# A change to a kernel

A Trainium2 kernel in raw Bass. Each change is traced through the code before it is run; then its result is given, and at the end why.

## The inputs

From the reference program:

~~~python
kernel_name = 'mk_lm_tower_d2_tok_ids512_r4_522131'
~~~

The reference program's inputs, by name, type and shape:

~~~text
x: int32 [64, 256]
L0_tok_weight: float32 [8000, 128]
L0_attn_Wqkv: float32 [384, 128]
L0_attn_temperature: float32 [8, 1, 1]
L0_attn_Wproj: float32 [128, 128]
L0_attn_bproj: float32 [128]
L0_ffn_W_router: float32 [128, 32]
L0_ffn_b_router: float32 [32]
L0_ffn_W_up: float32 [8, 128, 341]
L0_ffn_b_up: float32 [8, 341]
L0_ffn_W_down: float32 [32, 341, 128]
L0_ffn_b_down: float32 [32, 128]
L1_attn_Wq: float32 [128, 1024]
L1_attn_Wk: float32 [128, 1024]
L1_attn_Wv: float32 [128, 1024]
L1_attn_Wo: float32 [1024, 128]
L1_attn_bo: float32 [128]
L1_ffn_gate_w: float32 [128, 8]
L1_ffn_gate_b: float32 [8]
L1_ffn_w1: float32 [8, 128, 256]
L1_ffn_b1: float32 [8, 256]
L1_ffn_w2: float32 [8, 256, 128]
L1_ffn_b2: float32 [8, 128]
~~~

## The kernel

This version passes the check below. Parts that the changes do not touch are left out, as marked.

~~~python
from contextlib import ExitStack
import concourse.bass as bass
from concourse import mybir
F32 = mybir.dt.float32
F16 = mybir.dt.float16
F32R = mybir.dt.float32r
BF16 = mybir.dt.bfloat16
U32 = mybir.dt.uint32
U16 = mybir.dt.uint16
I32 = mybir.dt.int32
ALU = mybir.AluOpType
ACT = mybir.ActivationFunctionType
AX = mybir.AxisListType
P = 128
C = 128
NTOK = 64 * 256
NT = NTOK // P
TG = 4
NG = NT // TG
# ... lines 20 to 22 left out
CAP = NTOK // E0
FF = 341
FCH = (128, 128, FF - 256)
ROW = C + E0
H1 = 8
# ... lines 28 to 34 stand in the diff
AREAS = [E1 * (r + UT) for r in REGS]
BASES = [sum(AREAS[:k]) for k in range(NK)]
NUNS = [2 * TG * (g1 - g0) + E1 for g0, g1 in PORTS]
# ... lines 38 to 59 stand in the diff
    def __init__(self, eng, sem, base=0):
        self.eng, self.sem, self.base, self.n = eng, sem, base, 0
    def done(self, ins):
# ... lines 63 to 66 left out
def lm_tower(nc, x, L0_tok_weight, L0_attn_Wqkv, L0_attn_temperature, L0_attn_Wproj, L0_attn_bproj,
# ... lines 68 to 70 left out
    with ExitStack() as ctx:
        def sb(name, shape, dt=F32):
            return ctx.enter_context(nc.sbuf_tensor(name, shape, dt))
        def sem(name):
            return ctx.enter_context(nc.semaphore(name))
        bank = [ctx.enter_context(nc.psum_tensor(f"bank{n}", [P, 512], F32)) for n in range(8)]
        hbuf = nc.dram_tensor("hbuf", (NTOK, C), F32).ap()
        xrow = nc.dram_tensor("xrow", (NTOK, ROW), F32).ap()
        h3buf = nc.dram_tensor("h3buf", (NTOK, C), F32).ap()
# ... lines 80 to 82 left out
        spread_rows = nc.dram_tensor("spread_rows", (sum(AREAS), XW), F32).ap()
        bundle = nc.dram_tensor("bundle", (E1, P, WB), F32).ap()
# ... lines 85 to 141 left out
        before = sb("before", [P, P])
# ... lines 143 to 235 left out
        ends = sb("ends", [1, NK, E1], U32)
        ui = sb("ui", [P, NK], I32)
        uf = sb("uf", [P, NK])
        row0f = sb("row0f", [P, NK, E1])
# ... lines 240 to 245 left out
        unit_x = sb("unit_x", [P, NK], U32)
        unit_r = sb("unit_r", [P, NK], U32)
        pcf = pc[:].rearrange("p e t -> p (e t)")
        b2s = pcf[:, 3072:4096].rearrange("p (x c) -> p x c", x=E1)
        xu = kb[:, 2592:2592 + XR * XW].rearrange("p (u c) -> p u c", u=XR)
# ... lines 251 to 254 left out
        yw = pcf[:, 1024:1280].rearrange("p (u c) -> p u c", u=2)
        yu = pcf[:, 1280:1792].rearrange("p (u c) -> p u c", u=YR)
        vof = vo_place[:].rearrange("p k n -> p (k n)")
# ... lines 258 to 266 stand in the diff
        res = pcf[:, 3072:4096].rearrange("p (q j c) -> p q j c", q=2, j=TG)
        with ExitStack() as early:
            def sbe(name, shape):
                return early.enter_context(nc.sbuf_tensor(name, shape, F32))
# ... lines 271 to 359 left out
        g_ready = sem("g_ready")
        vo_mm = sem("vo_mm")
        vo_ready = sem("vo_ready")
        s_mm = sem("s_mm")
        max_ready = sem("max_ready")
        exp_ready = sem("exp_ready")
# ... lines 366 to 368 left out
        prT_ready = sem("prT_ready")
        head_mm = sem("head_mm")
        h3_ready = sem("h3_ready")
        h3_out = [sem(f"h3_out{p}") for p in range(2)]
        NB = NTOK // (2 * P)
        GBANK, VBANK, SBANK, TBANK, OBANK = 0, 2, (3, 4), 5, 1
        S_LAG, N_LAG, T_LAG, O_LAG = 1, 2, 4, 5
        PRN = 5
        def there(u, count=NB * H1):
            return not isinstance(u, int) or 0 <= u < count
# ... lines 379 to 385 left out
        lg4_ready = sem("lg4_ready")
# ... lines 387 to 390 left out
        rank_read = sem("rank_read")
# ... lines 392 to 396 left out
        table_ready = sem("table_ready")
        xu_in = [sem(f"xu_in{q}") for q in range(WR)]
# ... lines 399 to 405 stand in the diff
        yw_ready = sem("yw_ready")
        upu_mm = sem("upu_mm")
        hTu_ready = sem("hTu_ready")
        yu_ready = sem("yu_ready")
        z_out = [sem(f"z_out{q}") for q in range(YR)]
        z_in = [sem(f"z_in{p}") for p in range(2)]
        res_step = sem("res_step")
        res_ready = sem("res_ready")
# ... lines 414 to 426 stand in the diff
            return bank[7] if c < INSIDE else bank[(7, 5)[(c - INSIDE) % 2]]
        def free_at(c):
            return c if c <= INSIDE else c - 1
# ... lines 430 to 434 left out
        DTOK = NG * P - ATOK
        PIECES = ((0, 640), (640, 2048), (2048, DTOK))
# ... lines 437 to 447 stand in the diff
            for v in range(1, NP // 2 - 1):
                for w in range(2):
# ... lines 450 to 456 left out
        def _(sp):
# ... lines 458 to 473 left out
            def store_rows(g, p):
                sp.wait_ge(p_ready, g + 1)
                sp.dma_start(xrow_g[bass.ds(g, 1)].rearrange("a p j c -> (a p) j c"), xr[:, p]).then_inc(stored_x[p], 16)
            def one(v, w):
# ... lines 478 to 481 left out
                for p in range(2):
                    g = 2 * i + p
                    sp.wait_ge(h1_ready, g + 1)
                    sp.dma_start(hbuf_g[bass.ds(g, 1)].rearrange("a p j c -> (a p) j c"), h1[:, p]).then_inc(stored[p], 16)
# ... lines 486 to 491 left out
            def load_up(u, p):
                sp.dma_start(wup[:, p], L0_ffn_W_up[bass.ds(u, 1)].rearrange("a h f -> (a h) f")).then_inc(wup_in[p], 16)
            def load_down(e, p):
# ... lines 495 to 497 left out
                sp.dma_start(wdn[FCH[2]:FCH[2] + 1, p, 2], L0_ffn_b_down[bass.ds(e, 1)]).then_inc(wdn_in[p], 16)
# ... lines 499 to 510 left out
            def load_h2(n, p):
                sp.dma_start(hx[:, p], hbuf_b[bass.ds(n, 1)].rearrange("a p j c -> (a p) j c")).then_inc(h2_in[p], 16)
# ... lines 513 to 519 left out
            sp.wait_ge(consts4, 10 + 3 * NK)
# ... lines 521 to 523 left out
            def make_bundle():
                sp.wait_ge(w_c, 16 * (12 + NK))
                sp.wait_ge(b1_ready, 1)
                place = bundle.rearrange("x p c -> p x c")
# ... lines 528 to 531 left out
            def pad_regions(k):
                g1 = PORTS[k][1]
                sp.wait_ge(table_step, PER_TABLE * k + 1)
                for e in range(E1):
                    end = sp.value_load(ends[0:1, k, e:e + 1], min_val=0, max_val=BASES[k] + E1 * REGS[k] - UT)
                    sp.dma_start(spread_rows[bass.ds(end, UT)], padrow[:]).then_inc(padded, 16)
                sp.wait_ge(bundled, 64)
                sp.wait_ge(padded, 16 * E1 * (k + 1))
                sp.wait_ge(spread, 128 * g1)
                sp.wait_ge(table_ready, k + 1)
            def load_unit(t):
                k = portion_of(t)
                j = t - UNIT0[k]
                if t >= WR:
                    sp.wait_ge(yu_ready, t - WR + 1)
                if t >= XR:
                    sp.wait_ge(z_out[(t - XR) % YR], given(t - XR + 1, (t - XR) % YR))
                r = sp.value_load(unit_r[j:j + 1, k:k + 1], min_val=0, max_val=BASES[k] + AREAS[k] - UT)
                sp.dma_start(xu_at(t), spread_rows[bass.ds(r, UT)]).then_inc(xu_in[t % WR], 16)
# ... lines 551 to 564 stand in the diff
                    sp.dma_start(out_g[bass.ds(c - 2, 1)].rearrange("a p j c -> (a p) j c"), res[:, c % 2]).then_inc(out_done[c % 2], 16)
                if c < NG:
                    k = portion(c)
                    if c == PORTS[k][0]:
                        for q in range(YR):
                            sp.wait_ge(z_out[q], given(UNIT0[k + 1], q))
                        for q in range(2):
                            sp.wait_ge(h3_out[q], 16 * PORTS[k][1])
                    sp.dma_start(zx[:, c % 2], zbuf_g[bass.ds(c, 1)].rearrange("a p j c -> (a p) j c")).then_inc(z_in[c % 2], 16)
                    sp.dma_start(h3x[:, c % 2], h3buf_g[bass.ds(c, 1)].rearrange("a p j c -> (a p) j c")).then_inc(z_in[c % 2], 16)
# ... lines 575 to 610 stand in the diff
                sp.wait_ge(out_done[p], 16 * (NG // 2))
        @block.gpsimd
        def _(pool):
# ... lines 614 to 646 left out
            for k in range(NK):
                pool.iota(row0[:, k], pattern=[[REGS[k], E1]], base=BASES[k], channel_multiplier=0).then_inc(consts4, 1)
                pool.iota(ui[:, k:k + 1], pattern=[[0, 1]], base=BASES[k], channel_multiplier=UT).then_inc(consts4, 1)
            pool.wait_ge(consts4, 4 + 2 * NK)
# ... lines 651 to 660 left out
            pool.wait_ge(consts4, 12 + 3 * NK)
# ... lines 662 to 665 left out
            def gather(g, w, p):
                q = 2 * w + p
                pool.tensor_copy(idst[:, q], ids[:, bass.ds(TG * g, TG)]).then_inc(idst_ready, 1)
# ... lines 669 to 740 left out
            def double(g):
                xr4 = xr4s[g % 2]
                pool.wait_ge(xn4_ready, g + 1)
                pool.nop(nofuse=True)
                pool.tensor_copy(xr4[:, 1, :, 0:C], xr4[:, 0, :, 0:C]).then_inc(twice, 1)
            def scatter(g, k, j):
                if k == 0 and j == 0:
                    pool.wait_ge(twice, g + 1)
                    pool.wait_ge(pos_ready, g + 1)
                pool.nop(nofuse=True)
                pool.indirect_dma_start(out=spread_rows, out_offset=bass.IndirectOffsetOnAxis(ap=pos[:, k, j:j + 1], axis=0),
                                        in_=xr4s[g % 2][:, k, j], in_offset=None).then_inc(spread, 16)
            def residual(n):
                i, p = n // 2, n % 2
                pool.wait_ge(h2_in[p], 16 * (i + 1))
                if n >= 2:
                    pool.wait_ge(h3_ready, n - 1)
                pool.tensor_tensor(hb[:, p], hx[:, p], bo[:].unsqueeze(1).to_broadcast([P, 2, C]), ALU.add)\
                    .then_inc(hb_ready, 1)
            def give_unit(t):
                pool.wait_ge(yu_ready, t + 1)
                pool.nop(nofuse=True)
                pool.indirect_dma_start(out=zbuf, out_offset=bass.IndirectOffsetOnAxis(
                    ap=xu_at(t)[:, C + 1:XW].bitcast(U32), axis=0), in_=yu[:, t % YR], in_offset=None,
                    bounds_check=2 * NTOK - 1, oob_is_err=False).then_inc(z_out[t % YR], 16)
            def add_rows(c):
                pool.wait_ge(z_in[c % 2], 32 * (c // 2 + 1))
                if c >= 2:
                    pool.wait_ge(out_done[c % 2], 16 * (c // 2))
                pool.tensor_tensor(res[:, c % 2], zx[:, c % 2, :, 0:C], zx[:, c % 2, :, C:2 * C], ALU.add).then_inc(res_step, 1)
# ... lines 771 to 801 stand in the diff
        def _(act):
            act.wait_ge(consts, 7)
# ... lines 804 to 828 left out
            def probs_turned(g, p):
                act.wait_ge(pT_mm, g + 1)
                act.activation(kb[:, bass.ds(g * P, P)], bank[4 * p + 3][:, 0:P], ACT.Copy).then_inc(pT_ready, 1)
            def one(v, w):
                i = 2 * v + w
                g0, r0 = 2 * i, 2 * (i - 1)
                for p in range(2):
                    act.wait_ge(xT_mm, g0 + p + 1)
                    act.activation(xT[:, p], bank[4 * p][:, :], ACT.Copy).then_inc(xT_ready, 1)
                for p in range(2):
                    for m in range(2):
                        b2 = bank[4 * p + 1 + m][:, :].rearrange("p (j n) -> p j n", j=2)
                        act.wait_ge(kv_mm, 2 * (g0 + p) + m + 1)
# ... lines 842 to 846 left out
                for p in range(2):
                    act.wait_ge(q_mm, g0 + p + 1)
# ... lines 849 to 858 left out
                for p in range(2):
                    act.wait_ge(oT_mm, g0 + p + 1)
# ... lines 861 to 929 left out
            def exps(u, h):
                act.wait_ge(max_ready, u + 1)
                if u >= PRN:
                    act.wait_ge(prT_mm, u - PRN + 1)
                s2 = bank[SBANK[h % 2]]
                act.activation(pr[:, u % PRN, 0:P], s2[:, 0:P], ACT.Exp, bias=nmax[:, h % 4, 0:1],
                               accum_out=rsum[:, h % 4, 0:1])
                act.activation(pr[:, u % PRN, P:3 * P], s2[:, P:3 * P], ACT.Exp, bias=nmax[:, h % 4, 1:2],
                               accum_out=rsum[:, h % 4, 1:2]).then_inc(exp_ready, 1)
                if u + 2 < NB * H1:
                    set_mask(u + 2)
            def set_mask(u):
                if u >= 2:
                    act.wait_ge(exp_ready, u - 1)
# ... lines 944 to 951 left out
            def gates_turned(g):
                act.wait_ge(xT4_mm, g + 1)
                act.activation(xT4, bank[GBANK][:, :], ACT.Copy).then_inc(xT4_ready, 1)
            def gaps(g):
                act.wait_ge(gap_ready, g + 1)
                act.activation(tw[:, 1], gap[:], ACT.Exp).then_inc(gap_exp, 1)
            def unit_step(c):
                x, up, down = STEPS[c]
                act.wait_ge(xy_mm, c + 1)
                if x is not None:
                    act.activation(xTu[:, x % 2], xy_bank(c)[:, 0:P], ACT.Copy).then_inc(xTu_ready, 1)
                if down is not None:
                    if down >= 2:
                        act.wait_ge(yu_ready, down - 1)
                    act.activation(yw[:, down % 2], xy_bank(c)[:, P:2 * P], ACT.Copy, scale=xu_at(down)[:, C:C + 1])\
                        .then_inc(yw_ready, 1)
                if up is not None:
                    act.wait_ge(upu_mm, up + 1)
                    for k in range(2):
# ... lines 971 to 1023 stand in the diff
            dve.tensor_copy(idrowf[:], idrow[:]).then_inc(prep_c, 1)
            dve.wait_ge(consts, 7)
# ... lines 1026 to 1034 left out
            ROOT = 13
            def inv_sqrt(k, steps, v, y, t, h):
# ... lines 1037 to 1040 left out
                elif k == 1:
                    ins = dve.tensor_scalar(t.bitcast(U32), h.bitcast(U32), 1, None, ALU.logical_shift_right)
                elif k == 2:
                    ins = dve.tensor_scalar(y.bitcast(I32), t.bitcast(I32), -1.0, float(0x5F3759DF), ALU.mult, ALU.add)
                elif k == 3:
# ... lines 1046 to 1094 left out
            def one(v, w):
                i = 2 * v + w
                steps = Steps(dve, dve_step, BEFORE + sum(round_steps(j) for j in range(i)))
                g0, r0 = 2 * i, 2 * (i - 1)
# ... lines 1099 to 1109 left out
                for p in range(2):
                    ob = [bank[4 * p + 2 * m][:, 0:2 * (C + H0)] for m in range(2)]
                    for m in range(2):
                        dve.wait_ge(o_mm, 2 * (g0 + p) + m + 1)
                        last = dve.tensor_scalar(den[:, p, 2 * m:2 * m + 2], ob[m].rearrange("p (j n) -> p j n", j=2)[:, :, C:C + H0],
# ... lines 1115 to 1119 left out
                    for m in range(2):
                        for j in range(2):
                            o5 = ob[m][:, j * (C + H0):j * (C + H0) + C].rearrange("p (h d) -> p h d", h=H0)
                            last = dve.tensor_tensor(oo[:, p, 2 * m + j].rearrange("p (h d) -> p h d", h=H0), o5,
# ... lines 1124 to 1313 left out
                n_ = prep_now["steps"] = Steps(dve, prep_step, PREP * n)
# ... lines 1315 to 1333 left out
            def maxima(u, h):
                dve.wait_ge(s_mm, u + 1)
                s2 = bank[SBANK[h % 2]]
                dve.tensor_reduce(nmax[:, h % 4, 0:1], s2[:, 0:P], AX.X, ALU.max, negate=True)
                dve.tensor_reduce(nmax[:, h % 4, 1:2], s2[:, P:3 * P], AX.X, ALU.max, negate=True).then_inc(max_ready, 1)
            def inverses(u, h):
                dve.wait_ge(exp_ready, u + 1)
                dve.reciprocal(rinv[:, h % 4], rsum[:, h % 4]).then_inc(rinv_ready, 1)
            def norm_first(u, h):
                dve.wait_ge(rinv_ready, u + 1)
                dve.tensor_scalar(pr[:, u % PRN, 0:P], pr[:, u % PRN, 0:P], rinv[:, h % 4, 0:1], None, ALU.mult)
            def norm_rest(u, h):
                dve.tensor_scalar(pr[:, u % PRN, P:3 * P], pr[:, u % PRN, P:3 * P], rinv[:, h % 4, 1:2], None, ALU.mult)\
                    .then_inc(pr_ready, 1)
            def turn(u, h):
                dve.wait_ge(prT_mm, u + 1)
                if not isinstance(u, int) or u >= 2:
                    dve.wait_ge(head_mm, u - 1)
                dve.tensor_copy(prT[:, h % 2], bank[TBANK][:, 0:3 * P]).then_inc(prT_ready, 1)
# ... lines 1353 to 1355 left out
            def gate_stats(g):
# ... lines 1357 to 1367 left out
            def gate_root(k):
                if k < ROOT:
                    inv_sqrt(k, gate_steps["now"], mv4[:, :, 1], r4[:, 0], r4[:, 1], r4[:, 2])
            def gate_norm(g):
                gate_steps["now"].wait()
                hh = h3[:].rearrange("p q j c -> p (q j) c")
                if g >= 2:
                    dve.wait_ge(spread, 128 * (g - 1))
                for j in range(TG):
                    ins = dve.tensor_scalar(xr4s[g % 2][:, 0, j, 0:C], hh[:, j], mv4[:, j, 0:1], r4[:, 0, j:j + 1], ALU.subtract, ALU.mult)
                ins.then_inc(xn4_ready, 1)
            def gate_logits(g):
                dve.wait_ge(gate_mm, g + 1)
                dve.tensor_tensor(lg4[:], bank[GBANK][:, 0:TG * E1].rearrange("p (j x) -> p j x", j=TG),
                                  gb[:].unsqueeze(1).to_broadcast([P, TG, E1]), ALU.add).then_inc(lg4_ready, 1)
            def gate_top(g):
# ... lines 1384 to 1395 left out
            def gate_mask(g):
# ... lines 1397 to 1406 left out
            def gate_weights(g):
# ... lines 1408 to 1419 left out
            def gate_place(g):
# ... lines 1421 to 1432 left out
                dve.wait_ge(rank_read, g + 1)
# ... lines 1434 to 1448 left out
            def finish(n, q, i, p):
                dve.wait_ge(head_mm, H1 * n + H1)
                dve.wait_ge(hb_ready, n + 1)
                if not isinstance(n, int) or n >= 2:
                    dve.wait_ge(h3_out[q], 16 * (i - 1 + p))
                dve.tensor_tensor(h3[:, q], bank[OBANK][:, 0:2 * P].rearrange("p (j c) -> p j c", j=2), hb[:, q], ALU.add)\
                    .then_inc(h3_ready, 1)
            TABLE_PARTS = 7
            def table(k, r):
# ... lines 1458 to 1467 left out
                elif r == 3:
                    n_.done(dve.tensor_copy(nun[:], nuni[:]))
                elif r == 4:
                    n_.done(dve.tensor_tensor_scan(cun[:], ones[:, 0:E1], nun[:], 0.0, ALU.mult, ALU.add))
                    n_.done(dve.tensor_scalar(nun[:], nun[:], -float(UT), float(REGS[k]), ALU.mult, ALU.add))
                elif r == 5:
# ... lines 1474 to 1476 left out
                else:
                    n_.done(dve.tensor_scalar(unit_x[:, k:k + 1], ux[:], float(E1 - 1), None, ALU.min))
                    n_.done(dve.tensor_reduce(ur[:], past[:], AX.X, ALU.add))
                    n_.wait()
                    dve.tensor_tensor(unit_r[:, k:k + 1], uf[:, k:k + 1], ur[:], ALU.add).then_inc(table_ready, 1)
                    assert n_.n == PER_TABLE
            def unit_out(c):
                down = STEPS[c][2]
                if down is None:
# ... lines 1486 to 1488 left out
                    dve.wait_ge(z_out[down % YR], 16 * (down // YR))
                dve.nop(nofuse=True)
# ... lines 1491 to 1504 stand in the diff
                        def root_step(root=root):
                            for _ in range(root[2]):
# ... lines 1507 to 1515 stand in the diff
                            inverses(u - N_LAG, (h - N_LAG) % H1)
                        if there(u - S_LAG):
                            maxima(u - S_LAG, (h - S_LAG) % H1)
                        root_step()
                        if there(u - N_LAG):
                            norm_first(u - N_LAG, (h - N_LAG) % H1)
                        root_step()
                        if there(u - N_LAG):
                            norm_rest(u - N_LAG, (h - N_LAG) % H1)
                        root_step()
# ... lines 1526 to 1592 stand in the diff
        def _(pe):
            pe.wait_ge(consts, 7)
# ... lines 1595 to 1619 left out
            def one(v, w):
                i = 2 * v + w
                g0, r0 = 2 * i, 2 * (i - 1)
                for p in range(2):
                    pe.wait_ge(xn_ready, g0 + p + 1)
# ... lines 1625 to 1627 left out
                for p in range(2):
                    pe.wait_ge(xT_ready, g0 + p + 1)
# ... lines 1630 to 1642 left out
                for p in range(2):
                    pe.wait_ge(kv_ready, 4 * (g0 + p) + 4)
# ... lines 1645 to 1649 left out
                for p in range(2):
                    pe.wait_ge(q_ready, g0 + p + 1)
# ... lines 1652 to 1790 left out
            pe.wait_ge(consts4, 14 + 3 * NK)
            PARTS = ((1, 0), (0, 1), (0, 0))
            def turned(n):
                pe.wait_ge(xn3_ready, n + 1)
                if not first(n):
                    pe.wait_ge(vo_ready, 4 * n)
# ... lines 1797 to 1799 left out
            def scores(u, h, p, n):
                s2 = bank[SBANK[h % 2]]
                g = gT[:, h // 2 % 2, (h % 2) * 2 * P:(h % 2 + 1) * 2 * P]
                pe.wait_ge(g_ready, 4 * n + h // 2 + 1)
                pe.wait_ge(mask_set, u + 1)
                pe.matmul(s2[:, 0:P], g[:, 0:P], xT3[:, p, 0:P], start=False, stop=True, skip_group_check=True)
                pe.matmul(s2[:, P:3 * P], g[:, P:2 * P], xT3[:, p], start=False, stop=True, skip_group_check=True)\
                    .then_inc(s_mm, 1)
            def turns(u, h):
                pe.wait_ge(pr_ready, u + 1)
                if u >= 1:
                    pe.wait_ge(prT_ready, u)
                for k in range(3):
                    ins = pe.transpose(bank[TBANK][:, k * P:(k + 1) * P], pr[:, u % PRN, k * P:(k + 1) * P], ident[:])
                ins.then_inc(prT_mm, 1)
            def sums(u, h, p, n):
                o = bank[OBANK]
                pe.wait_ge(prT_ready, u + 1)
                if h == 0:
                    pe.wait_ge(vo_ready, 4 * n + 4)
                    if n >= 1:
                        pe.wait_ge(h3_ready, n)
# ... lines 1822 to 1824 left out
                pe.matmul(o[:, P:2 * P], prT[:, h % 2, 2 * P:3 * P], v1, start=False, stop=(h == H1 - 1),
                          skip_group_check=True).then_inc(head_mm, 1)
            def unit_step(c):
                x, up, down = STEPS[c]
                if upto(free_at(c), 0):
                    pe.wait_ge(xTu_ready, upto(free_at(c), 0))
# ... lines 1831 to 1840 stand in the diff
                    for k in range(2):
                        ins = pe.matmul(xy_bank(c)[:, P:2 * P], hTu[:, down % 3, k], wu_at(down)[:, F1 + k * C:F1 + (k + 1) * C],
                                        start=(k == 0), stop=(k == 1))
                ins.then_inc(xy_mm, 1)
                if up is not None:
                    pe.wait_ge(xTu_ready, up + 1)
                    if upto(free_at(c), 1):
                        pe.wait_ge(hTu_ready, upto(free_at(c), 1))
                    for k in range(2):
# ... lines 1850 to 1884 stand in the diff
                            for m, (a, b) in enumerate(PARTS):
                                ins = pe.matmul(bank[VBANK][:, :], x_part[b][:, p, (h % 2) * P:(h % 2 + 1) * P],
                                                wvo_part[a][:, 4 * (h // 2):4 * (h // 2) + 4], start=(m == 0), stop=(m == 2))
                            ins.then_inc(vo_mm, 1)
                        if there(u - T_LAG):
# ... lines 1890 to 1899 stand in the diff
                pe.wait_ge(xn4_ready, g + 1)
                for j in range(TG):
                    ins = pe.transpose(bank[GBANK][:, j * P:(j + 1) * P], xr4s[g % 2][:, 0, j, 0:C], ident[:])
                ins.then_inc(xT4_mm, 1)
            def gate_products(g):
                pe.wait_ge(xT4_ready, g + 1)
                for j in range(TG):
                    ins = pe.matmul(bank[GBANK][:, j * E1:(j + 1) * E1], xT4[:, j * P:(j + 1) * P], gw[:], start=True, stop=True)
                ins.then_inc(gate_mm, 1)
            def gate_ranks(g):
                pe.wait_ge(mask_ready, g + 1)
                for j in range(TG + 1):
                    o = bank[VBANK][:, j * E1:(j + 1) * E1]
                    if j < TG:
                        pe.matmul(o, beforeb[:], mask[:, j], start=True, stop=(j == 0))
                    for k in range(j):
                        ins = pe.matmul(o, onesb[:], mask[:, k], start=(j == TG and k == 0), stop=(k == j - 1))
                ins.then_inc(rank_mm, 1)
# ... lines 1918 to 1948 stand in the diff
        'L1_ffn_w1', 'L1_ffn_b1', 'L1_ffn_w2', 'L1_ffn_b2']
def kernel(**inputs):
# ... lines 1951 to 1956 left out
    for name in _INS:
        a = _np.ascontiguousarray(inputs[name])
        arrays[f"in_{name}_dram"] = a
        args.append(nc.dram_tensor(f"in_{name}_dram", a.shape, _mybir.dt.from_np(a.dtype), kind="ExternalInput").ap())
    args.append(nc.dram_tensor("out_0_dram", (64, 256, C), F32, kind="ExternalOutput").ap())
    lm_tower(nc, *args)
    r = _run(nc, [arrays], core_ids=[0])
    return r.results[0]["out_0_dram"]
~~~

## The check

Each version is built for the chip and then run in the instruction-level simulator with its race detector on. The run must end, and the outputs must be finite and agree with the reference within bounds. A version can fail by a data race, a semaphore race, a deadlock, NaN or inf, wrong values, a read of memory that it has not written, or a refusal by the build. The simulator fills memory that was never written with NaN and refuses most reads of bytes that still belong to an earlier tile.

## Change 1, to the kernel above

~~~diff
--- before.py
+++ after.py
@@ -28,7 +28,8 @@
 E1, F1 = 8, 256
 BIG = 1e30
 UT = P
-PORTS = ((0, 13), (13, 21), (21, 26), (26, 32))
+PORTS = ((0, 14), (14, 22), (22, 27), (27, 30), (30, 32))
+NKA = 3
 NK = len(PORTS)
 XR, WR, YR = 11, 8, 4
 REGS = [(g1 - g0) * TG * P + UT for g0, g1 in PORTS]
@@ -38,22 +39,23 @@
 UNIT0 = [sum(NUNS[:k]) for k in range(NK + 1)]
 WB = F1 + 2 * C + 2 + C
 LAGS = ((0, 1, 2), (0, 1, 3))
-END0, ER = UNIT0[NK - 1], 12
+END0, ER = UNIT0[NKA], 12
+RING = END0 + WR
 XW = C + 2
 NOWHERE = 1 << 20
 def portion(g):
     return [k for k, (g0, g1) in enumerate(PORTS) if g0 <= g < g1][0]
 def place_steps():
-    steps, at = [], {}
+    steps, at, ends, slot = [], {}, [], 0
     for k, (g0, g1) in enumerate(PORTS):
-        lags = LAGS[k == NK - 1]
+        lags = LAGS[k >= NKA]
+        slot = max(slot, (g1 + 2) * 2 * H1)
         for r in range(NUNS[k] + lags[2]):
-            unit = [UNIT0[k] + r - d if 0 <= r - d < NUNS[k] else None for d in lags]
-            slot = (g1 + 2) * 2 * H1 + r
-            if slot < NTOK // (2 * P) * H1:
-                at[slot] = len(steps)
-            steps.append(unit)
-    return steps, at
+            at[slot + r] = len(steps)
+            steps.append([UNIT0[k] + r - d if 0 <= r - d < NUNS[k] else None for d in lags])
+        slot += NUNS[k] + lags[2]
+        ends.append(slot)
+    return steps, at, ends
 def first(i):
     return isinstance(i, int) and i == 0
 class Steps:
@@ -258,9 +260,9 @@
         xu_end = pr_place[:].rearrange("p k n -> p (k n)")[:, 0:ER * XW].rearrange("p (u c) -> p u c", u=ER)
         wu_end = vof[:, 0:4 * WB].rearrange("p (u c) -> p u c", u=4)
         def xu_at(t):
-            return xu[:, t % XR] if t < END0 else xu_end[:, (t - END0) % ER]
+            return xu[:, t % XR] if t < RING else xu_end[:, (t - RING) % ER]
         def wu_at(t):
-            q = t % WR if t < END0 else (t - END0) % ER
+            q = t % WR if t < RING else (t - RING) % ER
             return wu[:, q] if q < 6 else wu_more[:, q - 6] if q < WR else wu_end[:, q - WR]
         zx = junk[:].bitcast(F32).rearrange("p (q j c) -> p q j c", q=2, j=TG)
         h3x = pcf[:, 2048:3072].rearrange("p (q j c) -> p q j c", q=2, j=TG)
@@ -399,7 +401,7 @@
         end_in = xu_in + [sem(f"end_in{q}") for q in range(WR, ER)]
         def end_there(j):
             q = j % ER
-            return 32 * (j // ER + 1 + (len(range(q, END0, WR)) if q < WR else 0))
+            return 32 * (j // ER + 1 + (len(range(q, RING, WR)) if q < WR else 0))
         xy_mm = sem("xy_mm")
         xTu_ready = sem("xTu_ready")
         bundled = sem("bundled")
@@ -414,13 +416,23 @@
         out_done = [sem(f"out_done{p}") for p in range(2)]
         NU = E0 // 4
         NP = NG // 2
-        STEPS, STEP_AT = place_steps()
-        INSIDE = len(STEP_AT)
+        def portion_of(t):
+            return [k for k in range(NK) if UNIT0[k] <= t < UNIT0[k + 1]][0]
+        def gated(i):
+            return 0 <= i < NG
+        STEPS, STEP_AT, STEP_END = place_steps()
+        U = NB * H1
+        NI = -(-(STEP_END[-1] + 4) // (2 * H1))
+        INSIDE = min(c for u, c in STEP_AT.items() if u >= U + H1)
+        SLOT_OF = {STEPS[c][0]: u for u, c in STEP_AT.items() if STEPS[c][0] is not None}
+        LOADS = {}
+        for t, u in SLOT_OF.items():
+            early = u - 4 if t < RING + WR else max(u - 4 - min(3, (t - RING - WR + 2) // 2), (PORTS[portion_of(t)][1] + 1) * 2 * H1 + H1 + 1)
+            LOADS.setdefault(early, []).append(t)
+        assert UNIT0[NKA] % WR == 0 and SLOT_OF[RING] >= U + H1
         PER_TABLE = 11
         def upto(c, d):
             return sum(st[d] is not None for st in STEPS[:max(c, 0)])
-        def portion_of(t):
-            return [k for k in range(NK) if UNIT0[k] <= t < UNIT0[k + 1]][0]
         def xy_bank(c):
             return bank[6] if c < INSIDE else bank[(6, 1)[(c - INSIDE) % 2]]
         def up_bank(c):
@@ -437,11 +449,10 @@
         LAST_PIECES = tuple((k * 1024, (k + 1) * 1024) for k in range(4))
         COUNTS = HIGH + 1 + 16 + 1
         RESULT_AT = {}
-        for k, (g0, g1) in enumerate(PORTS):
-            ended = (g1 + 2) * 2 * H1 + NUNS[k] + 2 + 6
+        for k, (g0, g1) in enumerate(PORTS[:-1]):
             for g in range(g0, g1):
-                if ended + 4 * (g - g0) + 3 < NB * H1:
-                    RESULT_AT[ended + 4 * (g - g0)] = g
+                RESULT_AT[STEP_END[k] + 6 + 4 * (g - g0)] = g
+        assert list(RESULT_AT.values()) == list(range(PORTS[-1][0]))
         def rounds(eng, one):
             for w in range(2):
                 one(0, w)
@@ -551,14 +562,19 @@
                 e = sp.value_load(unit_x[j:j + 1, k:k + 1], min_val=0, max_val=E1 - 1)
                 sp.dma_start(wu_at(t), bundle[bass.ds(e, 1)].rearrange("a p c -> (a p) c")).then_inc(xu_in[t % WR], 16)
             def load_end(t):
-                j = t - END0
-                if j >= ER:
+                k, q = portion_of(t), t - RING
+                j = t - UNIT0[k]
+                if q == 0:
+                    sp.wait_ge(head_mm, U)
+                if q >= ER:
                     sp.wait_ge(z_out[(t - ER) % YR], given(t - ER + 1, (t - ER) % YR))
-                r = sp.value_load(unit_r[j:j + 1, NK - 1:NK], min_val=0, max_val=BASES[NK - 1] + AREAS[NK - 1] - UT)
-                sp.dma_start(xu_at(t), spread_rows[bass.ds(r, UT)]).then_inc(end_in[j % ER], 16)
-                if j >= WR and j % 2 == 0:
-                    e = sp.value_load(unit_x[j:j + 1, NK - 1:NK], min_val=0, max_val=E1 - 1)
-                    sp.dma_start(wu_at(t), bundle[bass.ds(e, 1)].rearrange("a p c -> (a p) c")).then_inc(end_in[j % ER], 16)
+                r = sp.value_load(unit_r[j:j + 1, k:k + 1], min_val=0, max_val=BASES[k] + AREAS[k] - UT)
+                sp.dma_start(xu_at(t), spread_rows[bass.ds(r, UT)]).then_inc(end_in[q % ER], 16)
+                if q % 2 == 0:
+                    if q < WR:
+                        sp.wait_ge(yu_ready, t - WR + 1)
+                    e = sp.value_load(unit_x[j:j + 1, k:k + 1], min_val=0, max_val=E1 - 1)
+                    sp.dma_start(wu_at(t), bundle[bass.ds(e, 1)].rearrange("a p c -> (a p) c")).then_inc(end_in[q % ER], 16)
             def turn_result(c):
                 if c >= 2:
                     sp.wait_ge(res_ready, c - 1)
@@ -575,36 +591,24 @@
             def store_h(n):
                 sp.wait_ge(h3_ready, n + 1)
                 sp.dma_start(h3buf_b[bass.ds(n, 1)].rearrange("a p j c -> (a p) j c"), h3[:, n % 2]).then_inc(h3_out[n % 2], 16)
-            for u in range(NB * H1):
+            for u in range(NI * 2 * H1):
                 n, h = u // H1, u % H1
                 i, p = n // 2, n % 2
                 if h == 1 and n + 2 < NB:
                     sp.wait_ge(hb_ready, n + 1)
                     sp.wait_ge(xn3_ready, n + 1)
                     load_h2(n + 2, p)
-                if h == O_LAG and n >= 1:
+                if h == O_LAG and 1 <= n <= NB:
                     store_h(n - 1)
                 if u == 2 * H1:
                     make_bundle()
                 for k in range(NK):
-                    if (i, p, h) == (PORTS[k][1] + 1, 1, 4):
+                    if (i, p, h) == (PORTS[k][1] + 1, 1, 4 if k < NK - 1 else 0):
                         pad_regions(k)
-                if u + 4 in STEP_AT and STEPS[STEP_AT[u + 4]][0] is not None:
-                    load_unit(STEPS[STEP_AT[u + 4]][0])
+                for t in LOADS.get(u, ()):
+                    (load_unit if t < RING else load_end)(t)
                 if u in RESULT_AT:
                     turn_result(RESULT_AT[u])
-            store_h(NB - 1)
-            late = len(RESULT_AT)
-            turn_result(late)
-            pad_regions(NK - 1)
-            sp.wait_ge(yu_ready, END0)
-            sp.wait_ge(head_mm, NB * H1)
-            for t in range(UNIT0[NK - 1], UNIT0[NK]):
-                load_end(t)
-                if t - UNIT0[NK - 1] == 2 * XR and late + 1 < PORTS[NK - 1][0]:
-                    turn_result(late + 1)
-                if t - UNIT0[NK - 1] == 3 * XR and late + 2 < PORTS[NK - 1][0]:
-                    turn_result(late + 2)
             for c in range(PORTS[NK - 1][0], NG + 2):
                 turn_result(c)
             for p in range(2):
@@ -771,31 +775,25 @@
             def add_residual(c):
                 pool.wait_ge(res_step, c + 1)
                 pool.tensor_tensor(res[:, c % 2], res[:, c % 2], h3x[:, c % 2], ALU.add).then_inc(res_ready, 1)
-            for u in range(NB * H1):
+            for u in range(NI * 2 * H1):
                 n, h = u // H1, u % H1
                 i, p = n // 2, n % 2
-                if h == 0:
+                if h == 0 and n < NB:
                     residual(n)
-                if i >= 2 and 1 <= h <= TG:
-                    pool.wait_ge(exp_ready, u - 1)
+                if gated(i - 2) and i <= NG and 1 <= h <= TG:
+                    if u - 1 <= U:
+                        pool.wait_ge(exp_ready, u - 1)
                     scatter(i - 2, p, h - 1)
+                if i == NG + 1 and p == 0:
+                    scatter(NG - 1, h // TG, h % TG)
                 if u - 2 in STEP_AT and STEPS[STEP_AT[u - 2]][2] is not None:
                     give_unit(STEPS[STEP_AT[u - 2]][2])
-                if (p, h) == (1, 0) and i >= 1:
+                if (p, h) == (1, 0) and gated(i - 1):
                     double(i - 1)
-                if u - 2 in RESULT_AT:
+                if u - 2 in RESULT_AT and u < U:
                     add_rows(RESULT_AT[u - 2])
-                if u - 3 in RESULT_AT:
+                if u - 3 in RESULT_AT and u <= U:
                     add_residual(RESULT_AT[u - 3])
-            for k in range(2):
-                for j in range(TG):
-                    scatter(NG - 2, k, j)
-            double(NG - 1)
-            for k in range(2):
-                for j in range(TG):
-                    scatter(NG - 1, k, j)
-            for t in range(UNIT0[NK - 1], UNIT0[NK]):
-                give_unit(t)
             for q in range(YR):
                 pool.wait_ge(z_out[q], given(UNIT0[NK], q))
         @block.scalar
@@ -971,53 +969,43 @@
                         ins = act.activation(hTu[:, up % 3, k], up_bank(c)[:, k * P:(k + 1) * P], ACT.Relu,
                                              bias=wu_at(up)[:, F1 + 2 * C + k:F1 + 2 * C + k + 1])
                     ins.then_inc(hTu_ready, 1)
-            def heads(i, last):
+            def load_weights(t):
+                q = t - RING
+                k = portion_of(t)
+                j = t - UNIT0[k]
+                act.wait_ge(yu_ready, t - (WR if q < WR else ER) + 1)
+                e = act.value_load(unit_x[j:j + 1, k:k + 1], min_val=0, max_val=E1 - 1)
+                act.dma_start(wu_at(t), bundle[bass.ds(e, 1)].rearrange("a p c -> (a p) c")).then_inc(end_in[q % ER], 16)
+            def heads(i):
                 for p in range(2):
                     n = 2 * i + p
                     for h in range(H1):
                         u = H1 * n + h
                         if u - 1 in STEP_AT:
                             unit_step(STEP_AT[u - 1])
-                        if (p, h) == (1, 1) and there(i - 1):
+                        for t in LOADS.get(u, ()):
+                            if t >= RING and (t - RING) % 2:
+                                if t - RING < WR:
+                                    act.wait_ge(head_mm, U)
+                                act.wait_ge(table_ready, portion_of(t) + 1)
+                                load_weights(t)
+                        if (p, h) == (1, 1) and gated(i - 1):
                             gates_turned(i - 1)
-                        if h % 2 == 0:
+                        if h % 2 == 0 and n < NB:
                             act.wait_ge(g_mm, 4 * n + h // 2 + 1)
                             act.activation(gT[:, h // 2 % 2], bank[GBANK][:, :], ACT.Copy).then_inc(g_ready, 1)
-                        if h < 4:
+                        if h < 4 and n < NB:
                             act.wait_ge(vo_mm, 4 * n + h + 1)
                             act.activation(vo[:, p, h % 2, (h // 2) * 512:(h // 2 + 1) * 512], bank[VBANK][:, :], ACT.Copy)\
                                 .then_inc(vo_ready, 1)
-                        if h == 5 and not (last and p == 1):
+                        if h == 5 and n + 1 < NB:
                             turned(n + 1, 1 - p)
                         if there(u - S_LAG):
                             exps(u - S_LAG, (h - S_LAG) % H1)
-                        if (p, h) == (1, 5) and there(i - 1):
+                        if (p, h) == (1, 5) and gated(i - 1):
                             gaps(i - 1)
-            heads(0, False)
-            for i in range(1, NB // 2 - 1):
-                heads(i, False)
-            heads(NB // 2 - 1, True)
-            exps(NB * H1 - 1, H1 - 1)
-            gates_turned(NG - 1)
-            gaps(NG - 1)
-            def load_weights(t):
-                j = t - END0
-                if j >= ER:
-                    act.wait_ge(yu_ready, t - ER + 1)
-                e = act.value_load(unit_x[j:j + 1, NK - 1:NK], min_val=0, max_val=E1 - 1)
-                act.dma_start(wu_at(t), bundle[bass.ds(e, 1)].rearrange("a p c -> (a p) c")).then_inc(end_in[j % ER], 16)
-            act.wait_ge(table_ready, NK)
-            act.wait_ge(yu_ready, END0)
-            for j in range(WR):
-                load_weights(END0 + j)
-            act.wait_ge(head_mm, NB * H1)
-            for c in range(INSIDE, len(STEPS)):
-                x = STEPS[c][0]
-                if x is not None:
-                    ahead = x + WR - 1
-                    if (ahead - END0) % 2 and ahead - END0 >= WR and ahead < UNIT0[NK]:
-                        load_weights(ahead)
-                unit_step(c)
+            for i in range(NI):
+                heads(i)
         @block.vector
         def _(dve):
             dve.wait_ge(w_in, 16 * 7)
@@ -1491,14 +1479,22 @@
                 dve.scalar_tensor_tensor(out=yu[:, down % YR], in0=wu_at(down)[:, F1 + 2 * C + 2:WB],
                                          scalar=xu_at(down)[:, C:C + 1], in1=yw[:, down % 2], op0=ALU.mult, op1=ALU.add)\
                     .then_inc(yu_ready, 1)
-            def slots(i, last):
+            def results(c):
+                p = c % 2
+                dve.wait_ge(z_in[p], 32 * (c // 2 + 1))
+                if c >= 2:
+                    dve.wait_ge(out_done[p], 16 * (c // 2))
+                dve.tensor_tensor(res[:, p], zx[:, p, :, 0:C], zx[:, p, :, C:2 * C], ALU.add).then_inc(res_step, 1)
+                dve.wait_ge(res_step, c + 1)
+                dve.tensor_tensor(res[:, p], res[:, p], h3x[:, p], ALU.add).then_inc(res_ready, 1)
+            def slots(i):
                 for p in range(2):
                     n = 2 * i + p
                     for h in range(H1):
                         u = H1 * n + h
-                        if h in (1, 2, 3) and not (last and p == 1):
+                        if h in (1, 2, 3) and n + 1 < NB:
                             root = [prep_root, 5 * (h - 1), 1, 1]
-                        elif p == 0 and h in (6, 7) and there(i - 1):
+                        elif p == 0 and h in (6, 7) and gated(i - 1):
                             root = [gate_root, 7 * (h - 6), 1, 2]
                         else:
                             root = [None, 0, 0, 0]
@@ -1507,9 +1503,9 @@
                                 root[0](root[1])
                                 root[1] += 1
                             root[2], root[3] = root[3], root[2]
-                        if (p, h) == (1, 7) and there(i - 1):
+                        if (p, h) == (1, 7) and gated(i - 1):
                             gate_place(i - 1)
-                        if (p, h) == (1, 3) and there(i - 1):
+                        if (p, h) == (1, 3) and gated(i - 1):
                             gate_logits(i - 1)
                         root_step()
                         if there(u - N_LAG):
@@ -1526,67 +1522,28 @@
                         if there(u - T_LAG):
                             turn(u - T_LAG, (h - T_LAG) % H1)
                         root_step()
-                        if h == 0 and not (last and p == 1):
+                        if h == 0 and n + 1 < NB:
                             prep_stats(n + 1, 1 - p, i + p)
-                        if h == 3 and not (last and p == 1):
+                        if h == 3 and n + 1 < NB:
                             prep_norm(n + 1, 1 - p)
-                        if h == 6 and not (last and p == 1):
+                        if h == 6 and n + 1 < NB:
                             split(n + 1, 1 - p)
                         if h == O_LAG - 1 and there(u - O_LAG):
                             finish(n - 1, 1 - p, i, p)
-                        if (p, h) in GATE_SLOTS and there(i - 1):
+                        if (p, h) in GATE_SLOTS and gated(i - 1):
                             GATE_SLOTS[p, h](i - 1)
                         if u - 1 in STEP_AT:
                             unit_out(STEP_AT[u - 1])
                         for k in range(NK):
                             if i == PORTS[k][1] + 1 and p == 0 and h < TABLE_PARTS:
                                 table(k, h)
+                        if u - 2 in RESULT_AT and u >= U:
+                            results(RESULT_AT[u - 2])
             split(0, 0)
             GATE_SLOTS = {(0, 5): gate_stats, (0, 7): gate_norm, (1, 4): gate_top,
                           (1, 5): gate_mask, (1, 6): gate_weights}
-            slots(0, False)
-            slots(1, False)
-            for i in range(2, NB // 2 - 1):
-                slots(i, False)
-            slots(NB // 2 - 1, True)
-            U = NB * H1
-            inverses(U - 2, H1 - 2)
-            maxima(U - 1, H1 - 1)
-            norm_first(U - 2, H1 - 2)
-            norm_rest(U - 2, H1 - 2)
-            turn(U - 4, H1 - 4)
-            inverses(U - 1, H1 - 1)
-            norm_first(U - 1, H1 - 1)
-            norm_rest(U - 1, H1 - 1)
-            turn(U - 3, H1 - 3)
-            turn(U - 2, H1 - 2)
-            turn(U - 1, H1 - 1)
-            finish(NB - 1, 1, NB // 2, 0)
-            gate_stats(NG - 1)
-            for k in range(ROOT):
-                gate_root(k)
-            gate_norm(NG - 1)
-            gate_logits(NG - 1)
-            gate_top(NG - 1)
-            gate_mask(NG - 1)
-            gate_weights(NG - 1)
-            gate_place(NG - 1)
-            for r in range(TABLE_PARTS):
-                table(NK - 1, r)
-            def results(c):
-                p = c % 2
-                dve.wait_ge(z_in[p], 32 * (c // 2 + 1))
-                if c >= 2:
-                    dve.wait_ge(out_done[p], 16 * (c // 2))
-                dve.tensor_tensor(res[:, p], zx[:, p, :, 0:C], zx[:, p, :, C:2 * C], ALU.add).then_inc(res_step, 1)
-                dve.wait_ge(res_step, c + 1)
-                dve.tensor_tensor(res[:, p], res[:, p], h3x[:, p], ALU.add).then_inc(res_ready, 1)
-            late = len(RESULT_AT)
-            for c in range(INSIDE, len(STEPS)):
-                unit_out(c)
-                for r in range(3):
-                    if c - INSIDE == (4, 27, 38)[r] and late + r < PORTS[NK - 1][0]:
-                        results(late + r)
+            for i in range(NI):
+                slots(i)
             for c in range(PORTS[NK - 1][0], NG):
                 results(c)
         @block.tensor
@@ -1831,10 +1788,10 @@
                 if upto(free_at(c), 2):
                     pe.wait_ge(yw_ready, upto(free_at(c), 2))
                 if x is not None:
-                    if x < END0:
+                    if x < RING:
                         pe.wait_ge(xu_in[x % WR], 32 * (x // WR + 1))
                     else:
-                        pe.wait_ge(end_in[(x - END0) % ER], end_there(x - END0))
+                        pe.wait_ge(end_in[(x - RING) % ER], end_there(x - RING))
                     ins = pe.transpose(xy_bank(c)[:, 0:P], xu_at(x)[:, 0:C], ident[:])
                 if down is not None:
                     pe.wait_ge(hTu_ready, down + 1)
@@ -1850,35 +1807,35 @@
                         ins = pe.matmul(up_bank(c)[:, k * P:(k + 1) * P], wu_at(up)[:, k * P:(k + 1) * P], xTu[:, up % 2],
                                         start=True, stop=True)
                     ins.then_inc(upu_mm, 1)
-            def slots(i, last):
+            def slots(i):
                 for p in range(2):
                     n = 2 * i + p
                     for h in range(H1):
                         u = H1 * n + h
-                        if h == 0:
+                        if h == 0 and n < NB:
                             pe.wait_ge(parts_split, n + 3)
-                        if (p, h) == (1, 1) and there(i - 1):
-                            pe.wait_ge(g_ready, 4 * n + 1)
+                        if (p, h) == (1, 1) and gated(i - 1):
+                            pe.wait_ge(g_ready, min(4 * n + 1, 4 * NB))
                             gate_turn(i - 1)
-                        if (p, h) == (1, 3) and there(i - 1):
-                            pe.wait_ge(g_ready, 4 * n + 2)
+                        if (p, h) == (1, 3) and gated(i - 1):
+                            pe.wait_ge(g_ready, min(4 * n + 2, 4 * NB))
                             gate_products(i - 1)
-                        if h % 2 == 0:
-                            if (p, h) == (1, 2) and there(i - 1):
+                        if h % 2 == 0 and n < NB:
+                            if (p, h) == (1, 2) and gated(i - 1):
                                 pe.wait_ge(xT4_ready, i)
-                            if (p, h) == (1, 4) and there(i - 1):
+                            if (p, h) == (1, 4) and gated(i - 1):
                                 pe.wait_ge(lg4_ready, i)
                             for k in range(2):
                                 for m, (a, b) in enumerate(PARTS):
                                     ins = pe.matmul(bank[GBANK][:, k * 2 * P:(k + 1) * 2 * P], wqk_part[a][:, h + k], x_part[b][:, p],
                                                     start=(m == 0), stop=(m == 2))
                             ins.then_inc(g_mm, 1)
-                        if h == 5 and not (last and p == 1):
+                        if h == 5 and n + 1 < NB:
                             turned(n + 1)
                         if there(u - S_LAG):
                             scores(u - S_LAG, (h - S_LAG) % H1, p if h >= S_LAG else 1 - p, n if h >= S_LAG else n - 1)
-                        if h < 4:
-                            if h == 0 and p == 0 and there(i - 2):
+                        if h < 4 and n < NB:
+                            if h == 0 and p == 0 and gated(i - 2):
                                 pe.wait_ge(rank_read, i - 1)
                             if h > 0:
                                 pe.wait_ge(vo_ready, 4 * n + h)
@@ -1890,10 +1847,16 @@
                             turns(u - T_LAG, (h - T_LAG) % H1)
                         if there(u - O_LAG):
                             sums(u - O_LAG, (h - O_LAG) % H1, p if h >= O_LAG else 1 - p, n if h >= O_LAG else n - 1)
-                        if (p, h) == (1, 6) and there(i - 1):
-                            if not last:
+                        if (p, h) == (1, 6) and gated(i - 1):
+                            if n + 1 < NB:
                                 pe.wait_ge(xT3_ready, n + 2)
+                            if n >= NB:
+                                pe.wait_ge(vo_ready, 4 * NB)
+                                pe.wait_ge(rank_read, i - 1)
                             gate_ranks(i - 1)
+                        if u == U + H1:
+                            pe.wait_ge(prT_ready, U)
+                            pe.wait_ge(h3_ready, NB)
                         if u in STEP_AT:
                             unit_step(STEP_AT[u])
             def gate_turn(g):
@@ -1918,31 +1881,8 @@
             for k in range(2):
                 pe.matmul(bank[SBANK[k]][:, 0:3 * P], ident[:], causal[:], start=True, stop=True).then_inc(masks_begun, 1)
             turned(0)
-            slots(0, False)
-            slots(1, False)
-            for i in range(2, NB // 2 - 1):
-                slots(i, False)
-            slots(NB // 2 - 1, True)
-            U = NB * H1
-            scores(U - 1, H1 - 1, 1, NB - 1)
-            turns(U - 4, H1 - 4)
-            sums(U - 5, H1 - 5, 1, NB - 1)
-            turns(U - 3, H1 - 3)
-            sums(U - 4, H1 - 4, 1, NB - 1)
-            turns(U - 2, H1 - 2)
-            sums(U - 3, H1 - 3, 1, NB - 1)
-            turns(U - 1, H1 - 1)
-            sums(U - 2, H1 - 2, 1, NB - 1)
-            sums(U - 1, H1 - 1, 1, NB - 1)
-            pe.wait_ge(rank_read, NG - 1)
-            gate_turn(NG - 1)
-            gate_products(NG - 1)
-            pe.wait_ge(lg4_ready, NG)
-            gate_ranks(NG - 1)
-            pe.wait_ge(rank_read, NG)
-            pe.wait_ge(h3_ready, NB)
-            for c in range(INSIDE, len(STEPS)):
-                unit_step(c)
+            for i in range(NI):
+                slots(i)
 _INS = ['x', 'L0_tok_weight', 'L0_attn_Wqkv', 'L0_attn_temperature', 'L0_attn_Wproj', 'L0_attn_bproj',
         'L0_ffn_W_router', 'L0_ffn_b_router', 'L0_ffn_W_up', 'L0_ffn_b_up', 'L0_ffn_W_down', 'L0_ffn_b_down',
         'L1_attn_Wq', 'L1_attn_Wk', 'L1_attn_Wv', 'L1_attn_Wo', 'L1_attn_bo', 'L1_ffn_gate_w', 'L1_ffn_gate_b',
~~~

### Trace

1. The diff, in order.
- Constants: `PORTS` goes to five portions, plus `NKA = 3` and `RING = END0 + WR`. `place_steps` gives every step a slot.
- `xu_at`, `wu_at`, `end_there` switch at `RING`.
- `LOADS`, `SLOT_OF`, `STEP_END`, `NI`, `INSIDE` and `RESULT_AT` are recomputed.
- SP: `load_end`, and a loop to `NI * 2 * H1`; the tail goes.
- Pool: the loop is extended, with the last scatters and gives inside.
- Scalar: `load_weights` moves into `heads`.
- Vector: the `slots` tail is folded in, with `results` inside.
- Tensor: `slots` is folded in; waits on `prT_ready` and `h3_ready` come before banks 1 and 5 are shared.

2. Numbers. NG=32, NB=64, U=512. Sizes 14, 8, 5, 3, 2 give `NUNS` 120, 72, 48, 32, 24 and `UNIT0` 0, 120, 192, 240, 272, 296. END0=240 and RING=248, and 240 % 8 = 0. Slots are 256..377, 384..457, 464..513, 514..548 and 549..575, so `STEP_END` = 378, 458, 514, 549, 576. NI = ceil(580/16) = 37, which makes 592 slots. Slot 520 holds step 252, so INSIDE=252; unit 248 sits at slot 522, so the assert holds.

3. Does every step run on every engine? The last down is slot 575. Scalar and Vector handle it at 576 (`u - 1 in STEP_AT`), Pool at 577. All are below 592.

4. Attention tail. At u=512, `scores(511, 7, 1, 63)`: h=0 < S_LAG selects `1 - p` = 1 and `n - 1` = 63, as in the removed call. `turns(511)` falls at 515 and `sums(511)` at 516. DVE `turn(511)` is at 515, and `finish(63, 1, 32, 0)` at 516 equals the removed call. `store_h(63)` is at 517. No drain action is lost.

5. Gate of group 31 at i=32. `gate_stats` at (0,5) is u=517, after `finish` at 516. `gate_turn` at 521 waits `min(4*65+1, 256)` = 256, which is reachable. Reuse of bank 0 is held by `lg4_ready` at the i=31 (1,4) slot. `gate_ranks` at 526 waits `vo_ready` 256 and `rank_read` 31, so bank 2 is free.

6. Do banks 1 and 5 enter too soon? Step 253 is the first in bank 1/5, and `if u == U + H1:` waits `prT_ready` 512 and `h3_ready` 64 before step 252. That covers the last reads, by `turn(511)` and `finish(63)`. From there `free_at` = c-1, so the previous user of the same bank, step c-2, is waited for. Steps 246..251 use bank 6 with `free_at(c) = c`, so the lag of 3 is harmless there. `hTu` has three slots: unit j is read by PE at its step j+3, and up j+3 follows at j+4.

7. Scatter tail. Pool waits `exp_ready` only when u-1 <= 512, the final count. Group 30 goes at i=32 h=1..4 for both p. `double(31)` at 520 waits `xn4_ready` 32, produced at 519. Group 31 goes at 528..535, `h // TG, h % TG` covering eight pairs, after `pos_ready` 32 from `gate_place` at 527. Then `pad_regions(4)` at 536 waits `spread` 4096; `table(4, ·)` runs at 528..534. The order is consistent.

8. Portion 3. `table(3, ·)` is at i=31, p=0 (496..502), before `gate_place(30)` at 511. `pad_regions(3)` is at 508 and waits `spread` 3840, whose last scatter is Pool slot 508. First load is at 510, for unit 240.

9. Is `xu_end` written while `pr` lives, or `wu_end` while `vo` lives? `load_end` with q == 0 waits `head_mm` 512, and every later SP load follows it. On Scalar, each odd q < WR waits the same before q=9 and 11 touch `wu_end`. The last readers of `pr` and `vo` precede that count.

10. Weight slots 0..7 at q < 8: RING is a multiple of 8, so slot q last held unit t-8. Both queues wait `yu_ready` t-7. For q >= 12, SP waits `z_out` of t-12 (which follows its `yu_ready`), Scalar waits `yu_ready` t-11.

11. Can `end_in[q]`, which is `xu_in[q]` for q < 8, be met by the wrong increment? The x-row DMA of 248+q goes out before the `yu_ready` wait, while PE may still be waiting for unit 240+q. This matters, since the Trainium skill's DMA page warns of two in-flight DMAs on one semaphore. Unit 248: `head_mm` 512 is in PE slot 516, past the wait for 240 at slot 514. Unit 248 then makes SP wait `yu_ready` 241; unit 240's down is in slot 517, after PE's wait for 243, so 249 and 250 are safe. Unit 250 waits 243, meaning PE passed slot 519 and unit 245, covering 251 and 252. Unit 252 waits 245, meaning slot 521 and unit 247, covering 253, 254, 255. `end_there` adds 31 earlier rounds for each q: 8 divides 248. The order holds by counts.

12. Deadlock in the new blocking waits. Scalar at 519 waits `yu_ready` 242: unit 241 goes down at slot 518, and Scalar's part comes earlier in 519. At 521 it needs slot 520, before `gate_turn`. At 523 it needs DVE's `unit_out`, behind `gate_logits(31)`, whose `xT4_ready` Scalar gave at 521. At 525 it needs `unit_out` behind `gate_mask(31)`, while Scalar's `gaps` comes after the load. Would `gate_mask` wait on `gap_exp`? Its lines are left out; the exponential's natural consumer is `gate_weights` at 526, but this is not shown. SP at 524 waits `yu_ready` 247: slot 523, whose x is 249, was loaded at 519. No printed cycle.

13. Later loads: t=256 early is 525, then 526, 526, 527, 527, then slot-7. Unit t-12's give is Pool slot s-7 and needs only earlier loads. Unit 272 loads at 542, after pad at 536. Order in `LOADS` is monotone.

14. Results. `RESULT_AT`: 384..436, 464..492, 520..536, then 555, 559, 563. Pool handles groups 0..21, DVE 22..29 inside and 30, 31 after. Could DVE's `res_step` increment satisfy Pool's wait of 22? SP's `turn_result(22)` waits all `z_out` through unit 239, given by Pool at 515, after `add_residual(21)` at 495; DVE waits that load's `z_in`. Ordered. `turn_result(27)` at 555 waits units through 271, given by Pool at 550.

15. Names: `early` is rebound as an integer in `LOADS`, but the `with` block named so has closed by indentation. `U` is defined before the engine blocks. Partition index j reaches 119, below 128. SBUF growth is tens of bytes per table.

16. Weighing. No printed line yields a fault. The riskiest access is the early x-row DMA of unit 248 onward, on semaphores and places still draining; `sp.wait_ge(head_mm, U)` and the even units' `yu_ready` waits close it. The remaining doubt is the unseen `gate_mask`. The forecast is a pass.

Verdict before the run: it passes the check (chance of passing: 77 in 100).

### Result

The version passed the check. It also gave the right result on a Trainium2 chip.

## Why change 1 passed

A near version deadlocked:

~~~text
DeadlockException: Deadlock detected!
simulate(): machine quiescent with 5 timeline(s) still parked — deadlock:
  Core 0: ACT waits for DVE, DVE waits for ACT.
  Core 0: ACT is stuck at I-22321 (TensorLoad, kernel.py:977): yu_ready (Sem243) is 243 and must be >= 244. DVE I-39018 (TensorScalarPtr, kernel.py:1479) would add 1, but comes 1 instruction after I-39017, where DVE is stuck; 52 more instructions would add to it.
  Core 0: DVE is stuck at I-39017 (EventSemaphore, just before kernel.py:1479): yw_ready (Sem240) is 243 and must be >= 244. ACT I-22337 (Activation, kernel.py:964) would add 1, but comes 6 instructions after I-22321, where ACT is stuck; 52 more instructions would add to it.
[cut]
~~~

From that version to this one:

~~~diff
--- before.py
+++ after.py
@@ -428,5 +428,5 @@
         LOADS = {}
         for t, u in SLOT_OF.items():
-            early = u - 4 if t < RING else max(u - 4 - min(3, (t - RING) // 2), (PORTS[portion_of(t)][1] + 1) * 2 * H1 + H1 + 1)
+            early = u - 4 if t < RING + WR else max(u - 4 - min(3, (t - RING - WR + 2) // 2), (PORTS[portion_of(t)][1] + 1) * 2 * H1 + H1 + 1)
             LOADS.setdefault(early, []).append(t)
         assert UNIT0[NKA] % WR == 0 and SLOT_OF[RING] >= U + H1
~~~

The weak point is the lead of the Scalar weight loads. Slot 514 takes unit 240, so unit 248+q is transposed at slot 522+q. For odd q below 8, `load_weights` waits `yu_ready` 241+q, which needs unit 240+q's down product at PE slot 517+q. Scalar issues that unit's `yw_ready` activation in `unit_step(STEP_AT[u - 1])`, at u=518+q, just before the `LOADS` loop. A lead of `u - 4` puts the load in slot 518+q itself: no slot to spare.

The near version took `min(3, (t - RING) // 2)` more slots from unit 248 on. Unit 251 (slot 525) then loads at 520. There Scalar waits `yu_ready` 244, while its own activation for unit 243 comes only at 521. The message shows just that: ACT at 243 of 244, DVE at `yw_ready` 243 of 244, and the missing Activation 6 instructions behind ACT's wait. The unit number is computed from these counts.

`early = u - 4 if t < RING + WR` restores 521. From unit 256 the wait is `t - ER + 1`; the activation it needs is at s-8 or earlier and the load no earlier than s-7.

The rule comes from the code and the message: a wait must not precede, on one queue, the instruction that lets it end.

The trace in hindsight. The forecast was right. Step 12 decided it: it took the Scalar waits at 519, 521, 523 and 525 one by one and, for 519, placed Scalar's own activation first, the order that the near version breaks at 520.

Step 13 is false as a general statement: "Unit t-12's give is Pool slot s-7". For unit 272, s is 549 and unit 260 is given at 539, which is s-10; the gap between portions adds three slots. Its conclusion stands.

Step 16 named the early x-row DMA as riskiest; the near version's run points to the odd weight loads on Scalar instead.

Step 12 left `gate_mask` open because its lines are left out; the pass settles that no deadlock arises there.

To carry over. When a load is moved earlier on a queue that also issues the compute its wait depends on, find for each trip the slot where that queue issues that compute, and check that the wait comes after it, above all where the ring's depth (here `WR` against `ER`) changes.
